# A change to a kernel

A Trainium2 kernel in raw Bass. Each change is traced through the code before it is run; then its result is given, and at the end why.

## The inputs

From the reference program:

~~~python
kernel_name = 'mk_gnn_resnorm_d2_gnn_r8_b397a4'
~~~

The reference program's inputs, by name, type and shape:

~~~text
x: float32 [2500, 256]
src: int32 [80000]
dst: int32 [80000]
edge_attr_64: float32 [80000, 64]
edge_type_8: int32 [80000]
L0_gnn_basis: float32 [4, 256, 256]
L0_gnn_comp: float32 [8, 4]
L0_gnn_loop_weight: float32 [256, 256]
L0_gnn_bias_param: float32 [256]
L1_gnn_W1: float32 [320, 256]
L1_gnn_b1: float32 [256]
L1_gnn_W2: float32 [256, 256]
L1_gnn_b2: float32 [256]
L1_gnn_Wg: float32 [320, 256]
L1_gnn_bg: float32 [256]
L1_gnn_gamma: float32 [256]
L1_gnn_beta: float32 [256]
~~~

## The kernel

This version passes the check below. Parts that the changes do not touch are left out, as marked.

~~~python
from contextlib import ExitStack
import concourse.bass as bass
from concourse import mybir
F32 = mybir.dt.float32
F32R = mybir.dt.float32r
I32 = mybir.dt.int32
ALU = mybir.AluOpType
ACT = mybir.ActivationFunctionType
# ... lines 9 to 14 stand in the diff
def build(nc, x, xT, src, dst, etype, edge_T, basis, comp, loop_w, bias0,
          W1, b1, W2, b2, Wg, bg, gamma, beta, out):
    N, D = x.shape
    G = src.shape[0]
    TILES = G * GROUP
    DE = edge_T.shape[0]
    NB, NR = basis.shape[0], comp.shape[0]
    C = D // P
    NT = N // NODE_TILE
    PAIRS = G // 2
    NWIN = 2 * -(-N // (2 * WIN))
    NPAD = NWIN * WIN
    KB = C * NB
    assert G % 2 == 1 and NT * NODE_TILE == N and NT % 2 == 0 and 2 * DE == P and KB == 8
    GE = GROUP * P
    h_table = nc.dram_tensor("node_table", [N, 2 * D], F32, kind="Internal").ap()
    x1_dram = nc.dram_tensor("x1_rows", [N, D], F32, kind="Internal").ap()
    ctx = ExitStack()
    with ctx:
        def sb(name, shape, dt=F32):
            return ctx.enter_context(nc.sbuf_tensor(name, shape, dt))
        def sem(name):
            return ctx.enter_context(nc.semaphore(name))
        bank = [ctx.enter_context(nc.psum_tensor(f"bank{i}", [P, 512], F32)) for i in range(8)]
        ident = sb("ident", [P, P])
        iota = sb("iota", [P, NPAD])
        ones_r = sb("ones_r", [64, P], F32R)
# ... lines 42 to 48 stand in the diff
        base_row = sb("base_row", [1, P], I32)
        span_f = sb("span_f", [1, 2])
        span_i = sb("span_i", [1, 2], I32)
        basis_sb = sb("basis_sb", [P, KB, D])
        loop_sb = sb("loop_sb", [P, C, D])
# ... lines 54 to 61 left out
        w2 = sb("w2", [P, C, D])
        w2_hi = sb("w2_hi", [P, C, D], F32R)
        w2_lo = sb("w2_lo", [P, C, D], F32R)
        b2_two = sb("b2_two", [64, D])
        b2_r = sb("b2_r", [64, D], F32R)
# ... lines 67 to 88 stand in the diff
            size = 1
            for n in shape:
                size *= n
            cuts.append(cuts[-1] + size)
            assert cuts[-1] <= 4 * GROUP * D
            return rows_flat[:, cuts[-2]:cuts[-1]]
        stage = cut(2, KB, NODE_TILE).rearrange("p (q k n) -> p q k n", q=2, k=KB)
        table_s = cut(2, 2 * D).rearrange("p (q n) -> p q n", q=2)
        y = cut(2, D).rearrange("p (q n) -> p q n", q=2)
# ... lines 98 to 110 stand in the diff
        ext_ready, ext_turned, ext2_ready, span_ready, wide_ready, plan_wide, widest_ready, plan_ready = (
# ... lines 112 to 119 stand in the diff
        hot0_ready, whot_ready, sum0_ready, sum0_added, layer0_summed = (
            sem("hot0_ready"), sem("whot_ready"), sem("sum0_ready"), sem("sum0_added"), sem("layer0_summed"))
        node_in = [sem(f"node_in{q}") for q in range(2)]
        staged, mixed, mix_used, y_ready, stats_ready, var_ready, std_ready, rstd_ready = (
            sem("staged"), sem("mixed"), sem("mix_used"), sem("y_ready"), sem("stats_ready"), sem("var_ready"),
            sem("std_ready"), sem("rstd_ready"))
        x1_ready, x1_turned, x1T_ready = sem("x1_ready"), sem("x1_turned"), sem("x1T_ready")
        table_mm, table_ready = sem("table_mm"), sem("table_ready")
        x1_out, table_out = [sem(f"x1_out{q}") for q in range(2)], [sem(f"table_out{q}") for q in range(2)]
# ... lines 129 to 141 stand in the diff
            sem(f"f_{s}") for s in ("sum", "stats", "var", "std", "rstd", "norm", "scaled", "shifted", "res"))
        out_ready, passed = sem("out_ready"), sem("passed")
# ... lines 144 to 156 stand in the diff
            with eng.Fori(1, NT // 2 - 1) as i:
                step(0, 2 * i, i)
                step(1, 2 * i + 1, i)
# ... lines 160 to 176 stand in the diff
                return None
            return 2 * i + (k - lag) // GROUP, ((k - lag) // GROUP) % 2
        def settle(eng):
            eng.sem_inc(passed, 1)
        def nodes(n):
            return bass.ds(n * NODE_TILE, NODE_TILE)
# ... lines 183 to 197 stand in the diff
            def node_tile(q, n, i):
                sp.wait_ge(x1_ready, n + 1)
                sp.dma_start(x1_dram[nodes(n), :], x1_s[0:NODE_TILE, q, :]).then_inc(x1_out[q], 16)
                if not (static(n) and n >= NT - 2):
                    sp.wait_ge(mixed, n + 1)
                    sp.wait_ge(mix_used, n + 1)
                    load_nodes(q, n + 2)
                sp.wait_ge(table_ready, n + 1)
                sp.dma_start(h_table[nodes(n), :], table_s[0:NODE_TILE, q, :]).then_inc(table_out[q], 16)
            load_nodes(0, 0)
            load_nodes(1, 1)
# ... lines 209 to 224 stand in the diff
                sp.dma_start(x_s[0:NODE_TILE, q, :], x1_dram[nodes(n), :]).then_inc(x1_in[q], 16)
            def out_tile(q, n, i):
                sp.wait_ge(out_ready, n + 1)
                sp.dma_start(out[nodes(n), :], x1_s[0:NODE_TILE, q, :]).then_inc(out_done[q], 16)
                if not (static(n) and n >= NT - 2):
                    load_x1(q, n + 2)
            sp.wait_ge(mix_used, NT)
            load_x1(0, 0)
            load_x1(1, 1)
            node_pairs(sp, out_tile)
            for q in range(2):
                sp.wait_ge(out_done[q], 16 * (NT // 2))
# ... lines 237 to 270 stand in the diff
                return v.rearrange("(o n) -> o n", o=1).to_broadcast([P, n])
            for to, at in [
                (basis_sb[:, 0:NB, :], basis[:, 0:P, :].rearrange("b p n -> p b n")),
                (basis_sb[:, NB:KB, :], basis[:, P:D, :].rearrange("b p n -> p b n")),
# ... lines 275 to 298 left out
            def node_tile(q, n, i):
                act.wait_ge(var_ready, n + 1)
                act.activation(std[0:NODE_TILE, q, :], mv[0:NODE_TILE, q, 1:2], ACT.Sqrt,
                               bias=eps[0:NODE_TILE, 0:1]).then_inc(std_ready, 1)
# ... lines 303 to 308 left out
                act.activation(x1T[:, q, :, :].rearrange("p c n -> p (c n)"), bank[2 + q][:, 0:C * NODE_TILE],
                               ACT.Copy).then_inc(x1T_ready, 1)
# ... lines 311 to 313 left out
            def split_hi(g, q, i):
                act.wait_ge(edge_in[q], 32 * (i + 1))
                if not (static(g) and g < 2):
# ... lines 317 to 336 stand in the diff
            def out_tile(q, n, i):
                for h in range(2):
                    act.wait_ge(f_var, 2 * n + 1 + h)
                    act.activation(std[0:NODE_TILE, q, :], mv[0:NODE_TILE, q, 1:2], ACT.Sqrt,
                                   bias=eps[0:NODE_TILE, 0:1]).then_inc(f_std, 1)
# ... lines 342 to 348 left out
        def _(pe):
            pe.wait_ge(ident_set, 1)
            pe.wait_ge(ext_ready, 2)
            for s in range(2):
                pe.transpose(bank[s][0:G, 0:P], ext[:, s, 0:G], ident[:, :]).then_inc(ext_turned, 1)
            pe.wait_ge(wide_ready, 2)
            for s in range(2):
# ... lines 356 to 379 stand in the diff
                    if first:
                        for w in range(2):
                            step(q, w, w, True)
                    with pe.Fori(1 if first else 0, windows // 2 - 1) as w:
                        for v in range(2):
# ... lines 385 to 391 stand in the diff
                layer0(NWIN)
            pe.wait_ge(weights_in, 16 * 15)
            def mix(q, n, i):
# ... lines 395 to 401 left out
                for c in range(C):
                    last = pe.matmul(bank[q][0:NODE_TILE, 0:D], xT_s[:, q, c, :], loop_sb[:, c, :],
                                     start=False, stop=(c == C - 1))
                last.then_inc(mixed, 1)
            def node_tile(q, n, i):
# ... lines 407 to 411 left out
                for c in range(C):
                    last = pe.transpose(bank[2 + q][:, c * NODE_TILE:(c + 1) * NODE_TILE],
                                        x1_s[0:NODE_TILE, q, c * P:(c + 1) * P], ident[0:NODE_TILE, 0:NODE_TILE])
                last.then_inc(x1_turned, 1)
# ... lines 416 to 418 left out
                for c in range(C):
                    last = pe.matmul(bank[4 + q][0:NODE_TILE, :], x1T[:, q, c, :], wx[:, c, :],
                                     start=(c == 0), stop=(c == C - 1))
                last.then_inc(table_mm, 1)
            mix(0, 0, 0)
# ... lines 424 to 448 stand in the diff
                        for c in range(C):
# ... lines 450 to 457 stand in the diff
                        to = bank[4 + two][:, 0:D]
# ... lines 459 to 484 stand in the diff
            with pe.Else():
                layer1(NWIN)
            def out_tile(q, n, i):
                pe.wait_ge(sum_staged, n + 1)
                if not (static(n) and n < 2):
                    pe.wait_ge(f_sum, n - 1)
                for c in range(C):
                    last = pe.transpose(bank[2 + q][0:NODE_TILE, c * P:(c + 1) * P], stage[:, q, c, :], ident[:, :])
                last.then_inc(sum_turned, 1)
            node_pairs(pe, out_tile)
        @block.vector
        def _(dve):
            dve.memset(zero[:, :], 0.0).then_inc(consts, 1)
            dve.memset(b2_two[:, :], 0.0).then_inc(consts, 1)
# ... lines 499 to 506 stand in the diff
            dve.tensor_reduce(ext[:, 0, 0:G], by_group, AX.X, ALU.min).then_inc(ext_ready, 1)
            dve.tensor_reduce(ext[:, 1, 0:G], by_group, AX.X, ALU.max).then_inc(ext_ready, 1)
            dve.wait_ge(ext_turned, 2)
            dve.tensor_reduce(ext2[0:G, 0:1], bank[0][0:G, 0:P], AX.X, ALU.min).then_inc(ext2_ready, 1)
            dve.tensor_reduce(ext2[0:G, 1:2], bank[1][0:G, 0:P], AX.X, ALU.max).then_inc(ext2_ready, 1)
            dve.wait_ge(ext2_ready, 2)
            dve.tensor_tensor(ext2[0:G, 2:3], ext2[0:G, 1:2], ext2[0:G, 0:1], ALU.subtract).then_inc(span_ready, 1)
            dve.wait_ge(span_ready, 1)
            dve.tensor_copy(ext_wide[0:G, 0, :], ext2[0:G, 0:1].to_broadcast([G, P])).then_inc(wide_ready, 1)
            dve.tensor_copy(ext_wide[0:G, 1, :], ext2[0:G, 2:3].to_broadcast([G, P])).then_inc(wide_ready, 1)
            dve.wait_ge(plan_wide, 2)
            dve.tensor_copy(base_row[0:1, 0:G], bank[2][0:1, 0:G]).then_inc(plan_ready, 1)
            dve.tensor_reduce(span_f[0:1, 0:1], bank[3][0:1, 0:G], AX.X, ALU.max).then_inc(widest_ready, 1)
# ... lines 520 to 526 stand in the diff
            widest = dve.value_load(span_i[0:1, 0:1], min_val=0, max_val=N)
            dve.wait_ge(sums_zero, KB + C)
# ... lines 529 to 538 stand in the diff
            def layer0(windows):
                def comp_of_edges(q, g):
                    dve.tensor_tensor(
                        type_hot[:, :, :],
                        typ_f[:, bass.ds(g * GROUP, GROUP)].rearrange("p (j o) -> p j o", o=1).to_broadcast([P, GROUP, NR]),
                        iota[:, 0:NR].rearrange("p (o r) -> p o r", o=1).to_broadcast([P, GROUP, NR]),
                        ALU.is_equal).then_inc(type_hot_ready, 1)
                    dve.wait_ge(type_hot_ready, g + 1)
                    shape = [P, GROUP, NB, NR]
                    dve.tensor_tensor(
                        comp_prod[:, :, :, :],
                        type_hot[:, :, :].rearrange("p j (o r) -> p j o r", o=1).to_broadcast(shape),
                        comp_T[:, :, :].rearrange("p (o b) r -> p o b r", o=1).to_broadcast(shape),
                        ALU.mult).then_inc(comp_prod_ready, 1)
                    dve.wait_ge(comp_prod_ready, g + 1)
# ... lines 554 to 560 stand in the diff
                    shape = [P, GROUP, NB, WIN]
                    dve.tensor_tensor(
                        whot[:, slot, :, :, :],
                        hot[:, slot, :, :].rearrange("p j (o w) -> p j o w", o=1).to_broadcast(shape),
                        comp_e[:, q, :, :].rearrange("p j (b o) -> p j b o", o=1).to_broadcast(shape),
                        ALU.mult).then_inc(whot_ready, 1)
                def add(slot, s, base):
                    dve.wait_ge(sum0_ready, s + 1)
                    if not (static(s) and s == 0):
                        dve.wait_ge(sum0_added, s)
                    to = sumT0[:, :, bass.ds(base, WIN)]
                    dve.tensor_tensor(to, to, bank[6 + slot][:, 0:KB * WIN].rearrange("p (k w) -> p k w", k=KB),
                                      ALU.add).then_inc(sum0_added, 1)
                def release_rows():
# ... lines 575 to 604 stand in the diff
                layer0(1)
            with dve.Else():
                layer0(NWIN)
# ... lines 608 to 610 left out
            dve.tensor_copy(w2_hi[:, :, :], w2[:, :, :]).then_inc(w_hi, 1)
            dve.tensor_copy(b2_r[:, :], b2_two[:, :]).then_inc(w_hi, 1)
            dve.wait_ge(w_hi, 3)
            dve.tensor_tensor(we_lo[:, :], we[:, :], we_hi[:, :].bitcast(F32), ALU.subtract).then_inc(split_w, 2)
            dve.tensor_tensor(w2_lo[:, :, :], w2[:, :, :], w2_hi[:, :, :].bitcast(F32), ALU.subtract).then_inc(split_w, 2)
            dve.tensor_tensor(b2_r[32:33, :], b2_two[32:33, :], b2_r[32:33, :].bitcast(F32),
                              ALU.subtract).then_inc(split_w, 2)
# ... lines 618 to 637 left out
            def node_tile(q, n, i):
# ... lines 639 to 647 left out
                dve.tensor_tensor(table_s[0:T, q, :], bank[4 + q][0:T, :], bx_bc[0:T, :], ALU.add).then_inc(table_ready, 1)
            mixed_rows(0, 0, 0)
            node_pairs(dve, node_tile)
            def split_lo(g, q):
                dve.wait_ge(edge_hi, g + 1)
                dve.tensor_tensor(edge_r[DE:P, q, :], edge_f[DE:P, q, :], edge_r[DE:P, q, :].bitcast(F32),
                                  ALU.subtract).then_inc(edge_split, 1)
            def layer1(windows):
                split_lo(0, 0)
# ... lines 657 to 712 stand in the diff
            with dve.If(widest < WIN):
                layer1(1)
            with dve.Else():
                layer1(NWIN)
            def out_tile(q, n, i):
                dve.wait_ge(sum_turned, n + 1)
                dve.wait_ge(x1_in[q], 16 * (i + 1))
                dve.tensor_tensor(y[0:T, q, :], bank[2 + q][0:T, 0:D], x_s[0:T, q, :], ALU.add).then_inc(f_sum, 1)
# ... lines 721 to 739 left out
def kernel(x, src, dst, edge_attr_64, edge_type_8, L0_gnn_basis, L0_gnn_comp, L0_gnn_loop_weight,
# ... lines 741 to 746 left out
    N, D = x.shape
# ... lines 748 to 755 left out
        "dst": laid(np.asarray(dst).reshape(tiles, P).T),
        "etype": laid(np.asarray(edge_type_8).reshape(tiles, P).T),
# ... lines 758 to 770 left out
~~~

## The check

Each version is built for the chip and then run in the instruction-level simulator with its race detector on. The run must end, and the outputs must be finite and agree with the reference within bounds. A version can fail by a data race, a semaphore race, a deadlock, NaN or inf, wrong values, a read of memory that it has not written, or a refusal by the build. The simulator fills memory that was never written with NaN and refuses most reads of bytes that still belong to an earlier tile. The race detector takes semaphore waits and drains, with what follows from them, as order. Queue order serves between TensorE's matmuls and transposes, except in the row-tile case below; on another engine it does not order a compute instruction's write after an earlier compute instruction's read, whatever the distance. It also counts as data races, when nothing orders them, two engines on one PSUM bank and 32-partition quadrant, reads included; two matmuls from different row tiles of one tiling mode into one bank and quadrant; and two Pool instructions in which different Q7 cores both read or both write the same 16 partitions, the cores being counted from each operand's start partition. A wait on an engine's compute instruction covers its earlier compute instructions. Most reads of SBUF or PSUM bytes last written under another tensor's name are refused, padding included.

## Change 1, to the kernel above

~~~diff
--- before.py
+++ after.py
@@ -9,6 +9,7 @@
 AX = mybir.AxisListType
 P = 128
 GROUP = 5
+RING0 = 4
 WIN = 32
 NODE_TILE = 125
 EPS = 1e-5
@@ -42,7 +43,7 @@
         zero = sb("zero", [P, 1])
         dst_f = sb("dst_f", [P, TILES])
         typ_f = sb("typ_f", [P, TILES])
-        src_slot = sb("src_slot", [P, 2, GROUP], I32)
+        src_slot = sb("src_slot", [P, RING0, GROUP], I32)
         ext = sb("ext", [P, 2, P])
         ext2 = sb("ext2", [P, 4])
         ext_wide = sb("ext_wide", [P, 2, P])
@@ -67,22 +68,36 @@
         gamma_bc = sb("gamma_bc", [P, D])
         beta_bc = sb("beta_bc", [P, D])
         rows = sb("rows", [P, 2 * GROUP, 2 * D])
-        sumT0 = sb("sumT0", [P, KB, NPAD])
         sumT1 = sb("sumT1", [P, C, NPAD])
-        type_hot = sb("type_hot", [P, GROUP, NR])
-        comp_prod = sb("comp_prod", [P, GROUP, NB, NR])
-        comp_e = sb("comp_e", [P, 2, GROUP, NB])
         hot = sb("hot", [P, 2, GROUP, WIN])
-        whot = sb("whot", [P, 2, GROUP, NB, WIN])
+        hot_r = sb("hot_r", [P, 2, GROUP, WIN], F32R)
+        xT_s = sb("xT_s", [P, 2, C, NODE_TILE])
+        x_s = sb("x_s", [P, 2, D])
+        stats = sb("stats", [P, 2, 6])
+        mv = sb("mv", [P, 2, 2])
+        std = sb("std", [P, 2, 1])
+        rstd = sb("rstd", [P, 2, 1])
+        eps = sb("eps", [P, 1])
+        ctx0 = ExitStack()
+        with ctx0:
+            def sb0(name, shape, dt=F32):
+                return ctx0.enter_context(nc.sbuf_tensor(name, shape, dt))
+            sumT0 = sb0("sumT0", [P, KB, NPAD])
+            iota_i = sb0("iota_i", [P, NPAD], I32)
+            dst_i = sb0("dst_i", [P, TILES], I32)
+            typ_i = sb0("typ_i", [P, TILES], I32)
+            type_hot = sb0("type_hot", [P, GROUP, NR])
+            comp_prod = sb0("comp_prod", [P, GROUP, NB, NR])
+            comp_e = sb0("comp_e", [P, 2, GROUP, NB])
+            whot = sb0("whot", [P, 2, GROUP, NB, WIN])
         edge_f = sb("edge_f", [P, 2, GE])
         edge_r = sb("edge_r", [P, 2, GE], F32R)
-        h_hi = sb("h_hi", [P, 2, D], F32R)
-        h_lo = sb("h_lo", [P, 2, D], F32R)
-        msg = sb("msg", [P, 2 * GROUP, D])
-        iota_i = msg[:, :, :].rearrange("p t n -> p (t n)").bitcast(I32)
-        edge_words = edge_f[:, :, :].rearrange("p q n -> p (q n)").bitcast(I32)
-        dst_i, typ_i = edge_words[:, 0:TILES], edge_words[:, TILES:2 * TILES]
-        assert NPAD == 2 * GROUP * D and 2 * TILES <= 2 * GE
+        h_hi = sb("h_hi", [P, GROUP, D], F32R)
+        h_lo = sb("h_lo", [P, GROUP, D], F32R)
+        msg = sb("msg", [P, GROUP, D])
+        msg_hi = sb("msg_hi", [P, 2 * GROUP, D], F32R)
+        msg_lo = sb("msg_lo", [P, 2 * GROUP, D], F32R)
+        sum_rows = sb("sum_rows", [WIN, D])
         rows_flat = rows[:, :, :].rearrange("p t n -> p (t n)")
         cuts = [0]
         def cut(*shape):
@@ -98,13 +113,6 @@
         y2 = cut(2, D).rearrange("p (q n) -> p q n", q=2)
         x1_s = cut(2, D).rearrange("p (q n) -> p q n", q=2)
         x1T = cut(2, C, NODE_TILE).rearrange("p (q c n) -> p q c n", q=2, c=C)
-        xT_s = sb("xT_s", [P, 2, C, NODE_TILE])
-        x_s = sb("x_s", [P, 2, D])
-        stats = sb("stats", [P, 2, 6])
-        mv = sb("mv", [P, 2, 2])
-        std = sb("std", [P, 2, 1])
-        rstd = sb("rstd", [P, 2, 1])
-        eps = sb("eps", [P, 1])
         ident_set, iota_set, consts = sem("ident_set"), sem("iota_set"), sem("consts")
         edges_in, weights_in, b2_in = sem("edges_in"), sem("weights_in"), sem("b2_in")
         pool_zeroed, floats_ready, iota_ready = sem("pool_zeroed"), sem("floats_ready"), sem("iota_ready")
@@ -112,8 +120,8 @@
             sem("ext_ready"), sem("ext_turned"), sem("ext2_ready"), sem("span_ready"), sem("wide_ready"),
             sem("plan_wide"), sem("widest_ready"), sem("plan_ready"))
         sums_zero, comp_turned, split_w, w_hi = sem("sums_zero"), sem("comp_turned"), sem("split_w"), sem("w_hi")
-        src0_in = [sem(f"src0_in{q}") for q in range(2)]
-        x_in = [sem(f"x_in{q}") for q in range(2)]
+        src0_in = [sem(f"src0_in{q}") for q in range(RING0)]
+        x_in = [sem(f"x_in{q}") for q in range(RING0)]
         x_used = sem("x_used")
         type_hot_ready, comp_prod_ready, comp_e_ready = (
             sem("type_hot_ready"), sem("comp_prod_ready"), sem("comp_e_ready"))
@@ -129,13 +137,15 @@
         src1_in = [sem(f"src1_in{q}") for q in range(2)]
         edge_in = [sem(f"edge_in{q}") for q in range(2)]
         edge_hi, edge_split = sem("edge_hi"), sem("edge_split")
-        row_in = [sem(f"row_in{q}") for q in range(2)]
+        row_in = [sem(f"row_in{q}") for q in range(2 * GROUP)]
         z_ready, pre_ready, gate_ready, turned = (
             sem("z_ready"), sem("pre_ready"), sem("gate_ready"), sem("turned"))
         hi_ready, lo_ready, core_ready, msg_ready = (
             sem("hi_ready"), sem("lo_ready"), sem("core_ready"), sem("msg_ready"))
-        hot1_ready, sum1_ready, sum1_added, layer1_summed = (
-            sem("hot1_ready"), sem("sum1_ready"), sem("sum1_added"), sem("layer1_summed"))
+        msg_hi_ready, msg_lo_ready = sem("msg_hi_ready"), sem("msg_lo_ready")
+        hot1_ready, sum1_ready, sum1_kept, sum1_turned, sum1_added, layer1_summed = (
+            sem("hot1_ready"), sem("sum1_ready"), sem("sum1_kept"), sem("sum1_turned"), sem("sum1_added"),
+            sem("layer1_summed"))
         x1_in = [sem(f"x1_in{q}") for q in range(2)]
         sum_staged, sum_turned = sem("sum_staged"), sem("sum_turned")
         f_sum, f_stats, f_var, f_std, f_rstd, f_norm, f_scaled, f_shifted, f_res = (
@@ -144,13 +154,14 @@
         out_done = [sem(f"out_done{q}") for q in range(2)]
         def static(v):
             return isinstance(v, int)
-        def pairs(eng, step):
-            step(0, 0, 0)
-            step(1, 1, 0)
-            with eng.Fori(1, PAIRS) as i:
-                step(0, 2 * i, i)
-                step(1, 2 * i + 1, i)
-            step(0, G - 1, PAIRS)
+        def rounds(eng, ring, step):
+            for q in range(ring):
+                step(q, q, 0)
+            with eng.Fori(1, G // ring) as i:
+                for q in range(ring):
+                    step(q, ring * i + q, i)
+            for q in range(G % ring):
+                step(q, G - G % ring + q, G // ring)
         def node_pairs(eng, step):
             step(0, 0, 0)
             step(1, 1, 0)
@@ -160,17 +171,18 @@
             step(0, NT - 2, NT // 2 - 1)
             step(1, NT - 1, NT // 2 - 1)
         def ticks(eng, tick):
-            for k in range(2 * GROUP):
-                tick(k, 0)
-            with eng.Fori(1, PAIRS) as i:
+            for i in range(2):
                 for k in range(2 * GROUP):
                     tick(k, i)
-            for k in range(2 * GROUP):
+            with eng.Fori(2, PAIRS) as i:
+                for k in range(2 * GROUP):
+                    tick(k, i)
+            for k in range(3 * GROUP):
                 tick(k, PAIRS)
         def tile_at(k, i, lag):
             if static(i) and not 0 <= 2 * GROUP * i + k - lag < TILES:
                 return None
-            return 2 * GROUP * i + (k - lag), (k - lag) % (2 * GROUP), (k - lag) % 2
+            return 2 * GROUP * i + (k - lag), (k - lag) % (2 * GROUP), (k - lag) % GROUP, (k - lag) % 2
         def group_at(k, i, lag):
             at = tile_at(k, i, lag)
             if at is None or (k - lag) % GROUP:
@@ -183,15 +195,15 @@
         block = ctx.enter_context(nc.Block())
         @block.sync
         def _(sp):
-            sp.dma_start(dst_i, dst).then_inc(edges_in, 16)
-            sp.dma_start(typ_i, etype).then_inc(edges_in, 16)
+            sp.dma_start(dst_i[:, :], dst).then_inc(edges_in, 16)
+            sp.dma_start(typ_i[:, :], etype).then_inc(edges_in, 16)
             sp.dma_start(comp_bc[:, :],
                          comp.rearrange("(o r) b -> o (r b)", o=1).to_broadcast([P, NR * NB])).then_inc(edges_in, 16)
             def load_src0(q, g, i):
-                if not (static(g) and g < 2):
+                if not (static(g) and g < RING0):
                     sp.wait_ge(x_in[q], 16 * GROUP * i)
                 sp.dma_start(src_slot[:, q, :], src[g, :, :]).then_inc(src0_in[q], 16)
-            pairs(sp, load_src0)
+            rounds(sp, RING0, load_src0)
             def load_nodes(q, n):
                 sp.dma_start(xT_s[:, q, :, :], xT[:, :, nodes(n)]).then_inc(node_in[q], 16)
                 sp.dma_start(x_s[0:NODE_TILE, q, :], x[nodes(n), :]).then_inc(node_in[q], 16)
@@ -209,16 +221,15 @@
             node_pairs(sp, node_tile)
             def load_edges(q, g, i):
                 if not (static(g) and g < 2):
-                    sp.wait_ge(row_in[q], 16 * GROUP * i)
+                    for j in range(GROUP):
+                        sp.wait_ge(row_in[q * GROUP + j], 16 * i)
                 sp.dma_start(src_slot[:, q, :], src[g, :, :]).then_inc(src1_in[q], 16)
                 if not (static(g) and g < 2):
                     sp.wait_ge(edge_split, g - 1)
                 for half in range(2):
                     sp.dma_start(edge_f[half * DE:(half + 1) * DE, q, :],
                                  edge_T[:, bass.ds(g * GE, GE)]).then_inc(edge_in[q], 16)
-            sp.wait_ge(x_in[0], 16 * GROUP * (PAIRS + 1))
-            sp.wait_ge(x_in[1], 16 * GROUP * PAIRS)
-            pairs(sp, load_edges)
+            rounds(sp, 2, load_edges)
             for q in range(2):
                 sp.wait_ge(x1_out[q], 16 * (NT // 2))
             def load_x1(q, n):
@@ -237,34 +248,47 @@
         @block.gpsimd
         def _(pool):
             pool.memset(ident[:, :], 0.0).then_inc(pool_zeroed, 1)
-            pool.iota(iota_i, [[1, NPAD]], base=0, channel_multiplier=0).then_inc(iota_set, 1)
+            pool.iota(iota_i[:, :], [[1, NPAD]], base=0, channel_multiplier=0).then_inc(iota_set, 1)
             pool.wait_ge(pool_zeroed, 1)
             pool.affine_select(out=ident[:, :], in_=ident[:, :], compare_op=ALU.not_equal, fill=1.0,
                                base=0, pattern=[[-1, P]], channel_multiplier=1).then_inc(ident_set, 1)
+            x_slots = rows[:, :, :].rearrange("p t (h n) -> p (t h) n", h=2)
             def gather_x(q, g, i):
                 pool.wait_ge(src0_in[q], 16 * (i + 1))
-                if not (static(g) and g < 2):
-                    pool.wait_ge(x_used, g - 1)
-                settle(pool)
+                if not (static(g) and g < RING0):
+                    pool.wait_ge(x_used, g - (RING0 - 1))
+                    settle(pool)
                 for j in range(GROUP):
                     pool.indirect_dma_start(
-                        out=rows[:, q * GROUP + j, 0:D], out_offset=None, in_=x,
+                        out=x_slots[:, q * GROUP + j, :], out_offset=None, in_=x,
                         in_offset=bass.IndirectOffsetOnAxis(ap=src_slot[:, q, j:j + 1], axis=0)).then_inc(x_in[q], 16)
-            pairs(pool, gather_x)
-            def gather_rows(q, g, i):
-                pool.wait_ge(src1_in[q], 16 * (i + 1))
-                if not (static(g) and g < 2):
-                    pool.wait_ge(msg_ready, GROUP * (g - 1))
-                settle(pool)
-                for j in range(GROUP):
-                    pool.indirect_dma_start(
-                        out=rows[:, q * GROUP + j, :], out_offset=None, in_=h_table,
-                        in_offset=bass.IndirectOffsetOnAxis(ap=src_slot[:, q, j:j + 1], axis=0)).then_inc(row_in[q], 16)
+            rounds(pool, RING0, gather_x)
             for q in range(2):
                 pool.wait_ge(table_out[q], 16 * (NT // 2))
                 pool.wait_ge(x1_out[q], 16 * (NT // 2))
-            pool.wait_ge(x_used, G)
-            pairs(pool, gather_rows)
+            def gather_row(k, i, lag):
+                t, ten, five, _ = tile_at(k, i, lag)
+                if at := group_at(k, i, lag):
+                    pool.wait_ge(src1_in[at[1]], 16 * (i + (k - lag) // (2 * GROUP) + 1))
+                    settle(pool)
+                if not (static(t) and t < 2 * GROUP):
+                    pool.wait_ge(msg_ready, t - (2 * GROUP - 1))
+                    settle(pool)
+                pool.indirect_dma_start(
+                    out=rows[:, ten, :], out_offset=None, in_=h_table,
+                    in_offset=bass.IndirectOffsetOnAxis(ap=src_slot[:, ten // GROUP, five:five + 1], axis=0)
+                ).then_inc(row_in[ten], 16)
+            def tick(k, i):
+                if tile_at(k, i, -GROUP):
+                    gather_row(k, i, -GROUP)
+                if at := tile_at(k, i, 6):
+                    t, ten, five, _ = at
+                    pool.wait_ge(msg_hi_ready, t + 1)
+                    pool.tensor_tensor(msg_lo[:, ten, :], msg[:, five, :], msg_hi[:, ten, :].bitcast(F32),
+                                       ALU.subtract).then_inc(msg_lo_ready, 1)
+            for t in range(GROUP):
+                gather_row(t, 0, 0)
+            ticks(pool, tick)
         @block.scalar
         def _(act):
             def row(v, n):
@@ -317,20 +341,47 @@
                     act.wait_ge(z_ready, GROUP * (g - 1))
                 act.activation(edge_r[:, q, :], edge_f[:, q, :], ACT.Copy).then_inc(edge_hi, 1)
             split_hi(0, 0, 0)
-            def tick(k, i):
-                if at := group_at(k, i, -3):
-                    split_hi(*at, i + (k + 3) // (2 * GROUP))
-                if at := tile_at(k, i, 0):
-                    t, ten, two = at
-                    act.wait_ge(pre_ready, t + 1)
-                    act.activation(rows[:, ten, D:2 * D], rows[:, ten, D:2 * D], ACT.Sigmoid).then_inc(gate_ready, 1)
-                if at := tile_at(k, i, 1):
-                    t, ten, two = at
-                    act.wait_ge(turned, t + 1)
-                    if not (static(t) and t < 2):
-                        act.wait_ge(core_ready, t - 1)
-                    act.activation(h_hi[:, two, :], bank[2 + two][:, 0:D], ACT.Relu).then_inc(hi_ready, 1)
-            ticks(act, tick)
+            widest = act.value_load(span_i[0:1, 0:1], min_val=0, max_val=N)
+            def layer1(windows):
+                def keep(s):
+                    act.wait_ge(sum1_ready, s + 1)
+                    if not (static(s) and s == 0):
+                        act.wait_ge(sum1_turned, s)
+                    act.activation(sum_rows[:, :], bank[6][0:WIN, 0:D], ACT.Copy).then_inc(sum1_kept, 1)
+                def tick(k, i):
+                    if at := group_at(k, i, -3):
+                        split_hi(*at, i + (k + 3) // (2 * GROUP))
+                    if at := tile_at(k, i, 1):
+                        t, ten, _, _ = at
+                        act.wait_ge(pre_ready, t + 1)
+                        act.activation(rows[:, ten, D:2 * D], rows[:, ten, D:2 * D], ACT.Sigmoid).then_inc(gate_ready, 1)
+                    if at := tile_at(k, i, 5):
+                        t, ten, five, _ = at
+                        if (at := group_at(k, i, 5)) and not (static(at[0]) and at[0] < 2):
+                            act.wait_ge(sum1_ready, (at[0] - 1) * windows)
+                        act.wait_ge(msg_ready, t + 1)
+                        act.activation(msg_hi[:, ten, :], msg[:, five, :], ACT.Copy).then_inc(msg_hi_ready, 1)
+                    if at := tile_at(k, i, 1):
+                        t, _, five, two = at
+                        act.wait_ge(turned, t + 1)
+                        if not (static(t) and t < GROUP):
+                            act.wait_ge(core_ready, t - (GROUP - 1))
+                        act.activation(h_hi[:, five, :], bank[2 + two][:, 0:D], ACT.Relu).then_inc(hi_ready, 1)
+                    if windows == 1:
+                        if at := group_at(k, i, 12):
+                            keep(at[0])
+                    elif at := group_at(k, i, 11):
+                        g, q = at
+                        settle(act)
+                        if static(g) and g == 0:
+                            keep(0)
+                        with act.Fori(1 if static(g) and g == 0 else 0, windows) as w:
+                            keep(g * windows + w)
+                ticks(act, tick)
+            with act.If(widest < WIN):
+                layer1(1)
+            with act.Else():
+                layer1(NWIN)
             act.wait_ge(layer1_summed, 1)
             def stage_sum1(q, n):
                 act.activation(stage[:, q, 0:C, :], sumT1[:, :, nodes(n)], ACT.Copy).then_inc(sum_staged, 1)
@@ -356,24 +407,23 @@
                 pe.matmul(bank[2 + s][:, 0:G], ext_wide[0:G, s, :], ident[0:G, 0:G]).then_inc(plan_wide, 1)
             pe.wait_ge(plan_ready, 2)
             widest = pe.value_load(span_i[0:1, 0:1], min_val=0, max_val=N)
-            def group_sums(rhs, lhs, to, width):
-                for c in range(C):
-                    for j in range(GROUP):
-                        last = pe.matmul(to[:, c * width:(c + 1) * width], lhs(j, c), rhs(j),
-                                         start=(j == 0), stop=(j == GROUP - 1))
-                return last
+            x_slots = rows[:, :, :].rearrange("p t (h n) -> p (t h) n", h=2)
             def layer0(windows):
                 def step(q, slot, s, first):
                     pe.wait_ge(whot_ready, s + 1)
                     if not first:
                         pe.wait_ge(sum0_added, s - 1)
-                    return group_sums(lambda j: whot[:, slot, j, :, :].rearrange("p b w -> p (b w)"),
-                                      lambda j, c: rows[:, q * GROUP + j, c * P:(c + 1) * P],
-                                      bank[6 + slot], NB * WIN).then_inc(sum0_ready, 1)
+                    for c in range(C):
+                        for j in range(GROUP):
+                            last = pe.matmul(bank[6 + slot][:, c * NB * WIN:(c + 1) * NB * WIN],
+                                             x_slots[:, q * GROUP + j, c * P:(c + 1) * P],
+                                             whot[:, slot, j, :, :].rearrange("p b w -> p (b w)"),
+                                             start=(j == 0), stop=(j == GROUP - 1))
+                    last.then_inc(sum0_ready, 1)
                 def group(q, g, i):
                     pe.wait_ge(x_in[q], 16 * GROUP * (i + 1))
                     if windows == 1:
-                        step(q, q, g, static(g) and g < 2)
+                        step(q, q % 2, g, static(g) and g < 2)
                         return
                     first = static(g) and g == 0
                     settle(pe)
@@ -385,7 +435,7 @@
                             step(q, v, g * windows + 2 * w + v, False)
                     step(q, 0, g * windows + windows - 2, False)
                     step(q, 1, g * windows + windows - 1, False)
-                pairs(pe, group)
+                rounds(pe, RING0, group)
             with pe.If(widest < WIN):
                 layer0(1)
             with pe.Else():
@@ -424,25 +474,37 @@
             node_pairs(pe, node_tile)
             pe.wait_ge(split_w, 6)
             def layer1(windows):
-                def step(q, slot, s, first):
+                def sums(q, slot, s):
                     pe.wait_ge(hot1_ready, s + 1)
-                    if not first:
-                        pe.wait_ge(sum1_added, s - 1)
-                    return group_sums(lambda j: hot[:, slot, j, :],
-                                      lambda j, c: msg[:, q * GROUP + j, c * P:(c + 1) * P],
-                                      bank[6 + slot], WIN).then_inc(sum1_ready, 1)
+                    if not (static(s) and s == 0):
+                        pe.wait_ge(sum1_kept, s)
+                    for j in range(GROUP):
+                        for part in (msg_hi, msg_lo):
+                            last = pe.matmul(bank[6][0:WIN, 0:D], hot_r[:, slot, j, :], part[:, q * GROUP + j, :],
+                                             start=(j == 0 and part is msg_hi),
+                                             stop=(j == GROUP - 1 and part is msg_lo))
+                    last.then_inc(sum1_ready, 1)
+                def turn(s):
+                    pe.wait_ge(sum1_kept, s + 1)
+                    if not (static(s) and s == 0):
+                        pe.wait_ge(sum1_added, s)
+                    settle(pe)
+                    for c in range(C):
+                        last = pe.transpose(bank[7][:, c * WIN:(c + 1) * WIN], sum_rows[:, c * P:(c + 1) * P],
+                                            ident[0:WIN, 0:WIN])
+                    last.then_inc(sum1_turned, 1)
                 def tick(k, i):
                     if at := tile_at(k, i, 0):
-                        t, ten, two = at
+                        t, ten, five, two = at
                         if at := group_at(k, i, 0):
                             pe.wait_ge(edge_split, at[0] + 1)
                         if not (static(t) and t < 2):
                             pe.wait_ge(pre_ready, t - 1)
-                        lhs = edge_r[:, ten // GROUP, (ten % GROUP) * P:(ten % GROUP + 1) * P]
+                        lhs = edge_r[:, ten // GROUP, five * P:(five + 1) * P]
                         pe.matmul(bank[two][:, :], lhs, we_hi[:, :], start=True, stop=False)
                         pe.matmul(bank[two][:, :], lhs, we_lo[:, :], start=False, stop=True).then_inc(z_ready, 1)
                     if at := tile_at(k, i, 1):
-                        t, ten, two = at
+                        t, ten, _, two = at
                         pe.wait_ge(pre_ready, t + 1)
                         if not (static(t) and t < 2):
                             pe.wait_ge(lo_ready, t - 1)
@@ -450,8 +512,8 @@
                             last = pe.transpose(bank[2 + two][:, c * P:(c + 1) * P],
                                                 rows[:, ten, c * P:(c + 1) * P], ident[:, :])
                         last.then_inc(turned, 1)
-                    if at := tile_at(k, i, 2):
-                        t, ten, two = at
+                    if at := tile_at(k, i, 3):
+                        t, _, five, two = at
                         pe.wait_ge(lo_ready, t + 1)
                         if not (static(t) and t < 2):
                             pe.wait_ge(msg_ready, t - 1)
@@ -459,26 +521,29 @@
                         pe.matmul(to, ones_r[:, :], b2_r[:, :], start=True, stop=False)
                         for c in range(C):
                             part = slice(c * P, (c + 1) * P)
-                            pe.matmul(to, h_hi[:, two, part], w2_hi[:, c, :], start=False, stop=False)
-                            pe.matmul(to, h_hi[:, two, part], w2_lo[:, c, :], start=False, stop=False)
-                            last = pe.matmul(to, h_lo[:, two, part], w2_hi[:, c, :], start=False, stop=(c == C - 1))
+                            pe.matmul(to, h_hi[:, five, part], w2_hi[:, c, :], start=False, stop=False)
+                            pe.matmul(to, h_hi[:, five, part], w2_lo[:, c, :], start=False, stop=False)
+                            last = pe.matmul(to, h_lo[:, five, part], w2_hi[:, c, :], start=False, stop=(c == C - 1))
                         last.then_inc(core_ready, 1)
-                    if at := group_at(k, i, 8):
+                    if at := group_at(k, i, 11):
                         g, q = at
-                        pe.wait_ge(msg_ready, GROUP * (g + 1))
+                        pe.wait_ge(msg_lo_ready, GROUP * (g + 1))
                         if windows == 1:
-                            step(q, q, g, static(g) and g < 2)
+                            sums(q, q, g)
                         else:
+                            settle(pe)
                             first = static(g) and g == 0
-                            settle(pe)
                             if first:
-                                for w in range(2):
-                                    step(q, w, w, True)
-                            with pe.Fori(1 if first else 0, windows // 2 - 1) as w:
+                                sums(q, 0, 0)
+                                turn(0)
+                                sums(q, 1, 1)
+                                turn(1)
+                            with pe.Fori(1 if first else 0, windows // 2) as w:
                                 for v in range(2):
-                                    step(q, v, g * windows + 2 * w + v, False)
-                            step(q, 0, g * windows + windows - 2, False)
-                            step(q, 1, g * windows + windows - 1, False)
+                                    sums(q, v, g * windows + 2 * w + v)
+                                    turn(g * windows + 2 * w + v)
+                    if windows == 1 and (at := group_at(k, i, 13)):
+                        turn(at[0])
                 ticks(pe, tick)
             with pe.If(widest < WIN):
                 layer1(1)
@@ -499,8 +564,8 @@
             dve.memset(ones_r[:, :].bitcast(F32), 1.0).then_inc(consts, 1)
             dve.memset(eps[:, :], EPS).then_inc(consts, 1)
             dve.wait_ge(edges_in, 48)
-            dve.tensor_copy(dst_f[:, :], dst_i).then_inc(floats_ready, 1)
-            dve.tensor_copy(typ_f[:, :], typ_i).then_inc(floats_ready, 1)
+            dve.tensor_copy(dst_f[:, :], dst_i[:, :]).then_inc(floats_ready, 1)
+            dve.tensor_copy(typ_f[:, :], typ_i[:, :]).then_inc(floats_ready, 1)
             dve.tensor_copy(comp_T[:, :, :], comp_bc[:, :].rearrange("p (r b) -> p b r", r=NR)).then_inc(comp_turned, 1)
             dve.wait_ge(floats_ready, 2)
             by_group = dst_f[:, :].rearrange("p (g j) -> p g j", j=GROUP)
@@ -520,7 +585,7 @@
             dve.wait_ge(widest_ready, 1)
             dve.tensor_copy(span_i[0:1, 0:1], span_f[0:1, 0:1]).then_inc(plan_ready, 1)
             dve.wait_ge(iota_set, 1)
-            dve.tensor_copy(iota[:, :], iota_i).then_inc(iota_ready, 1)
+            dve.tensor_copy(iota[:, :], iota_i[:, :]).then_inc(iota_ready, 1)
             dve.wait_ge(iota_ready, 1)
             dve.wait_ge(comp_turned, 1)
             dve.wait_ge(plan_ready, 2)
@@ -529,10 +594,10 @@
             def base_of(g):
                 at = base_row[0:1, g:g + 1] if static(g) else base_row[0:1, bass.ds(g, 1)]
                 return dve.value_load(at, min_val=0, max_val=NPAD - WIN)
-            def make_hot(slot, g, base, ready):
+            def make_hot(to, g, base, ready):
                 shape = [P, GROUP, WIN]
                 return dve.tensor_tensor(
-                    hot[:, slot, :, :],
+                    to,
                     dst_f[:, bass.ds(g * GROUP, GROUP)].rearrange("p (j o) -> p j o", o=1).to_broadcast(shape),
                     iota[:, bass.ds(base, WIN)].rearrange("p (o w) -> p o w", o=1).to_broadcast(shape),
                     ALU.is_equal).then_inc(ready, 1)
@@ -554,7 +619,7 @@
                     dve.tensor_reduce(comp_e[:, q, :, :], comp_prod[:, :, :, :], AX.X, ALU.add).then_inc(comp_e_ready, 1)
                     dve.wait_ge(comp_e_ready, g + 1)
                 def weigh(q, slot, g, s, base, first):
-                    make_hot(slot, g, base, hot0_ready)
+                    make_hot(hot[:, slot, :, :], g, base, hot0_ready)
                     dve.wait_ge(hot0_ready, s + 1)
                     if not first:
                         dve.wait_ge(sum0_ready, s - 1)
@@ -575,30 +640,30 @@
                     dve.sem_inc(x_used, 1)
                 if windows == 1:
                     def group(q, g, i):
-                        comp_of_edges(q, g)
-                        weigh(q, q, g, g, base_of(g), static(g) and g < 2)
+                        comp_of_edges(q % 2, g)
+                        weigh(q % 2, q % 2, g, g, base_of(g), static(g) and g < 2)
                         if not (static(g) and g == 0):
-                            add(1 - q, g - 1, base_of(g - 1))
+                            add(1 - q % 2, g - 1, base_of(g - 1))
                             release_rows()
-                    pairs(dve, group)
-                    add(0, G - 1, base_of(G - 1))
+                    rounds(dve, RING0, group)
+                    add((G - 1) % 2, G - 1, base_of(G - 1))
                     release_rows()
                 else:
                     def group(q, g, i):
-                        comp_of_edges(q, g)
+                        comp_of_edges(q % 2, g)
                         settle(dve)
                         first = static(g) and g == 0
                         if first:
                             for w in range(2):
-                                weigh(q, w, g, w, w * WIN, True)
+                                weigh(0, w, g, w, w * WIN, True)
                                 add(w, w, w * WIN)
                         with dve.Fori(1 if first else 0, windows // 2) as w:
                             for v in range(2):
                                 s = g * windows + 2 * w + v
-                                weigh(q, v, g, s, (2 * w + v) * WIN, False)
+                                weigh(q % 2, v, g, s, (2 * w + v) * WIN, False)
                                 add(v, s, (2 * w + v) * WIN)
                         release_rows()
-                    pairs(dve, group)
+                    rounds(dve, RING0, group)
                 dve.wait_ge(sum0_added, G * windows)
                 dve.sem_inc(layer0_summed, 1)
             with dve.If(widest < WIN):
@@ -657,56 +722,55 @@
                 def hot1(slot, g, s, base, first):
                     if not first:
                         dve.wait_ge(sum1_ready, s - 1)
-                    make_hot(slot, g, base, hot1_ready)
-                def add(slot, s, base):
-                    dve.wait_ge(sum1_ready, s + 1)
+                    make_hot(hot_r[:, slot, :, :], g, base, hot1_ready)
+                def add(s, base):
+                    dve.wait_ge(sum1_turned, s + 1)
                     if not (static(s) and s == 0):
                         dve.wait_ge(sum1_added, s)
                     to = sumT1[:, :, bass.ds(base, WIN)]
-                    dve.tensor_tensor(to, to, bank[6 + slot][:, 0:C * WIN].rearrange("p (c w) -> p c w", c=C),
+                    dve.tensor_tensor(to, to, bank[7][:, 0:C * WIN].rearrange("p (c w) -> p c w", c=C),
                                       ALU.add).then_inc(sum1_added, 1)
                 def tick(k, i):
                     if at := group_at(k, i, -2):
                         split_lo(*at)
                     if at := tile_at(k, i, 0):
-                        t, ten, two = at
-                        if at := group_at(k, i, 0):
-                            dve.wait_ge(row_in[at[1]], 16 * GROUP * (i + 1))
+                        t, ten, _, two = at
+                        dve.wait_ge(row_in[ten], 16 * (i + 1))
                         dve.wait_ge(z_ready, t + 1)
                         dve.tensor_tensor(rows[:, ten, :], bank[two][:, :], rows[:, ten, :], ALU.add).then_inc(pre_ready, 1)
-                    if at := tile_at(k, i, 1):
-                        t, ten, two = at
+                    if at := tile_at(k, i, 2):
+                        t, _, five, two = at
                         dve.wait_ge(hi_ready, t + 1)
-                        dve.scalar_tensor_tensor(out=h_lo[:, two, :], in0=bank[2 + two][:, 0:D], scalar=0.0,
-                                                 in1=h_hi[:, two, :].bitcast(F32), op0=ALU.max,
+                        dve.scalar_tensor_tensor(out=h_lo[:, five, :], in0=bank[2 + two][:, 0:D], scalar=0.0,
+                                                 in1=h_hi[:, five, :].bitcast(F32), op0=ALU.max,
                                                  op1=ALU.subtract).then_inc(lo_ready, 1)
-                    if at := tile_at(k, i, 2):
-                        t, ten, two = at
-                        if (at := group_at(k, i, 2)) and not (static(at[0]) and at[0] < 2):
-                            dve.wait_ge(sum1_ready, (at[0] - 1) * windows)
+                    if at := tile_at(k, i, 4):
+                        t, ten, five, two = at
+                        if not (static(t) and t < GROUP):
+                            dve.wait_ge(msg_lo_ready, t - (GROUP - 1))
                         dve.wait_ge(gate_ready, t + 1)
                         dve.wait_ge(core_ready, t + 1)
-                        dve.tensor_tensor(msg[:, ten, :], rows[:, ten, D:2 * D], bank[4 + two][:, 0:D],
+                        dve.tensor_tensor(msg[:, five, :], rows[:, ten, D:2 * D], bank[4 + two][:, 0:D],
                                           ALU.mult).then_inc(msg_ready, 1)
                     if windows == 1:
-                        if at := group_at(k, i, 7):
+                        if at := group_at(k, i, 10):
                             g, q = at
                             hot1(q, g, g, base_of(g), static(g) and g < 2)
-                        if at := group_at(k, i, 9):
-                            g, q = at
-                            add(q, g, base_of(g))
-                    elif at := group_at(k, i, 8):
+                        if at := group_at(k, i, 14):
+                            add(at[0], base_of(at[0]))
+                    elif at := group_at(k, i, 11):
                         g, q = at
+                        settle(dve)
                         first = static(g) and g == 0
                         if first:
                             for w in range(2):
                                 hot1(w, g, w, w * WIN, True)
-                                add(w, w, w * WIN)
+                                add(w, w * WIN)
                         with dve.Fori(1 if first else 0, windows // 2) as w:
                             for v in range(2):
                                 s = g * windows + 2 * w + v
                                 hot1(v, g, s, (2 * w + v) * WIN, False)
-                                add(v, s, (2 * w + v) * WIN)
+                                add(s, (2 * w + v) * WIN)
                 ticks(dve, tick)
                 dve.wait_ge(sum1_added, G * windows)
                 dve.sem_inc(layer1_summed, 1)
~~~

### Trace

1. Hunks in diff order.
 - `RING0 = 4`; `src_slot` grows to four slots.
 - `xT_s`, `x_s`, `stats` to `eps` move up; `sumT0`, `iota_i`, `dst_i`, `typ_i`, `type_hot`, `comp_prod`, `comp_e`, `whot` go into `ctx0`, closed before `edge_f`, `edge_r`, `h_hi`, `h_lo`, `msg`, `msg_hi`, `msg_lo`, `sum_rows`; `hot_r` is new.
 - Semaphores: `src0_in`, `x_in` four each; `row_in` ten; `msg_hi_ready`, `msg_lo_ready`, `sum1_kept`, `sum1_turned` new.
 - `rounds` replaces `pairs`; `ticks` has two static trips and a 15-tick tail; `tile_at` returns four values.
 - Sync: load loops, `x_in` waits removed.
 - Pool: `x_slots`, per-tile `gather_row`, `msg_lo`.
 - Scalar: `value_load`, lags, `msg_hi`, `keep`.
 - Tensor: `sums` into bank 6, `turn` into bank 7, lags.
 - Vector: `q % 2`, lags, `hot_r`, `add` from bank 7.

2. Sizes. The removed assert `NPAD == 2 * GROUP * D` held, and `D` is 256 (C = 2), so NPAD = 2560. `ctx0` takes 81920 + 10240 + 5120 + about 1 KB, near 98 KB, plus 8·TILES. The later tensors take 5·5120 + 2·10240 + 1024 = 47104 bytes, under that. The rest is near 97 KB with estimated hidden weights, so the peak is near 195 KB plus TILES terms, against about 208 KiB that the Trainium skill's SBUF page calls usable. Enough slack remains.

3. Does a write to the overlay meet a late `ctx0` access? The first overlay writer is SP's `edge_f` DMA, issued after `node_pairs(sp, node_tile)`, which ends with `sp.wait_ge(table_ready, n + 1)` for the last n. That count follows staging of `sumT0`, the mix matmuls and, before them, `layer0_summed` after `sum0_added` reached `G * windows`. `whot` reads precede `sum0_ready`; `dst_i` and `iota_i` reads precede `floats_ready` and `iota_ready`, both waited on. ACT writes `edge_r` after `edge_in`, everything else follows. Each new tensor is written whole per slice before its read: `edge_f` by two half DMAs, `msg_hi` before `msg_lo`, `sum_rows` by `keep`. Closed, under their own names.

4. Does removing SP's final `x_in` waits leave `src_slot` slots 0 and 1 racing with gathers? PE's group waits `16 * GROUP * (i + 1)` on every group, including the G % 4 tail, and `table_ready` depends on all those sums. Gathers have finished. Likewise for Pool's removed `x_used, G`, since `table_out` follows it.

5. Ring of four. g = 0..3 static, then g = 4i + q, then the tail. g = 4 reuses slot 0: `wait_ge(x_used, 1)` means group 0 released after its sums. g = 7 waits 4. `x_slots` has 20 slots, q·5 + j reaching 19. Parity of g equals q % 2, and G - 1 is even, matching `add((G - 1) % 2, ...)`. An `x_in[q]` round holds 80 increments, and the next round cannot start before PE consumed them. SP's wait of 80·i precedes the index load that permits round i. The now conditional `settle` for g < 4 leaves the `src0_in` wait itself in place.

6. Tick coverage. T = 10i + k; last tile is 10·PAIRS + 4. In the loop's last trip lag -5 at k = 9 gives 10·PAIRS + 4, in bounds. The tail reaches k = 14: lag 14 hits group G - 1 exactly; lag 6 finishes at k = 10. At i = 2 the smallest tile is 20 - 14 = 6, and lag 14 group starts are 10 and 15 (g = 2, 3), so treating nonstatic groups as g >= 2 is right.

7. Pool and row slots. Tile t waits `msg_ready >= t - 9`, meaning tile t - 10 was multiplied, after its gate and transpose. `row_in[ten]` has one DMA of 16 per round; DVE waits 16(i+1). `src1_in`: k = 5 gives (5+5)//10 = 1, waiting for round i + 1, tile 10i + 10; k = 0 gives round i, q = 1. Both right. SP overwrites a `src_slot` only after all five `row_in` of the prior round. No semaphore value is met ambiguously.

8. Message chain. Is `msg[five]` overwritten early? DVE waits `msg_lo_ready >= t - 4`, tile t - 5, whose `msg_lo` followed `msg_hi`. `msg_hi[ten]` for group g waits `sum1_ready >= (g - 1) * windows`, so sums of g - 2 are done; those waited for `msg_lo`. Pool's `msg_lo[ten]` inherits this through `msg_hi_ready`. `h_hi[five]` waits `core_ready >= t - 4`; `h_lo` inherits it through `hi_ready`. Closed.

9. Deadlock in one window, middle T: PE z(T) needs `pre` T-2; transpose T-1 needs pre T-1; core T-3 needs lo T-3 (DVE tick T-1) and msg T-5 (tick T-1). DVE lo T-2 needs ACT tick T-1; msg T-4 needs core from PE tick T-1 and `msg_lo` of T-9 from pool tick T-3. ACT msg_hi T-5 needs DVE tick T-1. Sums at 5g+11 need pool tick 5g+10 and hot at 5g+10; keep at 5g+12, turn at 5g+13, add at 5g+14. Every dependency points to an earlier tick, except z(T) to pre(T), which comes first on DVE. No cycle.

10. Many windows: `sums`, `keep`, `turn`, `hot1` and `add` all run at lag 11 at the end of their tick, after that tick's tile work, with windows iterations each; group 0 peels 2 on PE and DVE and 1 on ACT, then loops to the same total. PE `sums(s)` waits kept s; ACT keep s waits turned s; `turn(s)` waits kept s+1 and added s. It advances.

11. PSUM. Bank 6 is written by PE on partitions 0:32 and read by ACT; the next sum waits `sum1_kept`. Bank 7 is read by DVE; the next turn waits `sum1_added`. Accumulation starts only on the first hi product; no second group shares bank 6. Transposes give [128, 32] at c·32, matching `(c w)`. Banks 2+two: relu, then lo, then retranspose after `lo_ready`.

12. Operand legality. `sums` uses F32R on both sides, produced as F32R by DVE, ACT and Pool. Pool reads SBUF only, starting at partition 0. Would Pool's F32R output be refused? The Trainium skill does not say so, and the printed lines show nothing against it. ACT's `value_load` of `span_i` follows `edge_in`, hence the plan.

13. No fault was found. The riskiest new access is the overlay write into freed `ctx0` bytes, closed by `sp.wait_ge(table_ready, n + 1)`; second is Pool's F32R write. The forecast is a pass.

Verdict before the run: it passes the check (chance of passing: 77 in 100).

### Result

The version passed the check.

## Why change 1 passed

A near version read memory that it had not written, or went out of bounds:

~~~text
RuntimeError: Attempt to read data for sbuf tensor sumT0 (id: 40) accessed memory that's potentially conflicting with
  - x_s (line 36, 
~~~

From that version to this one:

~~~diff
--- before.py
+++ after.py
@@ -72,4 +72,11 @@
         hot = sb("hot", [P, 2, GROUP, WIN])
         hot_r = sb("hot_r", [P, 2, GROUP, WIN], F32R)
+        xT_s = sb("xT_s", [P, 2, C, NODE_TILE])
+        x_s = sb("x_s", [P, 2, D])
+        stats = sb("stats", [P, 2, 6])
+        mv = sb("mv", [P, 2, 2])
+        std = sb("std", [P, 2, 1])
+        rstd = sb("rstd", [P, 2, 1])
+        eps = sb("eps", [P, 1])
         ctx0 = ExitStack()
         with ctx0:
@@ -107,11 +114,4 @@
         x1_s = cut(2, D).rearrange("p (q n) -> p q n", q=2)
         x1T = cut(2, C, NODE_TILE).rearrange("p (q c n) -> p q c n", q=2, c=C)
-        xT_s = sb("xT_s", [P, 2, C, NODE_TILE])
-        x_s = sb("x_s", [P, 2, D])
-        stats = sb("stats", [P, 2, 6])
-        mv = sb("mv", [P, 2, 2])
-        std = sb("std", [P, 2, 1])
-        rstd = sb("rstd", [P, 2, 1])
-        eps = sb("eps", [P, 1])
         ident_set, iota_set, consts = sem("ident_set"), sem("iota_set"), sem("consts")
         edges_in, weights_in, b2_in = sem("edges_in"), sem("weights_in"), sem("b2_in")
@@ -489,4 +489,5 @@
                     if not (static(s) and s == 0):
                         pe.wait_ge(sum1_added, s)
+                    settle(pe)
                     for c in range(C):
                         last = pe.transpose(bank[7][:, c * WIN:(c + 1) * WIN], sum_rows[:, c * P:(c + 1) * P],
~~~

The change lets later tensors reuse the bytes of the `ctx0` tensors, so everything allocated after that block must stay unwritten until layer 0 has finished with them. The place most easily broken is the node buffers. SP issues `load_nodes(0, 0)` and `load_nodes(1, 1)` right after `rounds(sp, RING0, load_src0)`, with no wait on `layer0_summed`, while Vector may still be adding into `sumT0`.

The passing version allocates `xT_s`, `x_s`, `stats`, `mv`, `std`, `rstd` and `eps` above `ctx0 = ExitStack()`, so they share no byte with `sumT0`. The near version differs by declaring them after `x1T`, beyond the block; it also lacks `settle(pe)` in `turn`, which allocates nothing and cannot make this overlap. Counting from the start of `sumT0`, 47104 bytes of later tensors and 2000 of `xT_s` put `x_s` near byte 49104, inside the 81920 bytes of `sumT0`. The message names this pair, `sumT0` and `x_s`; which read of `sumT0` was refused is not shown, likely Vector's add or the staging. The rule is the check's: most reads of SBUF or PSUM bytes last written under another tensor's name are refused.

What still overlays `sumT0` starts with `edge_f`, and SP loads that after `sp.wait_ge(table_ready, n + 1)` for the last tile. Before the change no tensor overlaid `sumT0`.

On a chip. No chip run of this version is shown, and a pass in the simulator leaves that open.

The trace in hindsight. The forecast was right. Step 3 decided it, but it closed only the remaining overlay, `edge_f` onward. Step 1 saw that `xT_s` and its neighbours "move up", and no step asked why; that placement is what the near run shows to matter.

Step 9 is false in "Every dependency points to an earlier tick, except z(T) to pre(T)": Scalar's Relu of tile T-1 also waits for `turned` from the transpose of T-1, both at lag 1. It makes no cycle, since that transpose needs only earlier-tick results.

Step 2's "near 97 KB" rests on a guess about left-out weights; the chain from `table_ready` to `layer0_summed` in steps 3 and 4 rests partly on left-out lines. The pass settles the build's space and Pool's F32R output.

To carry over. When buffers are freed so that later allocations reuse their bytes, list every tensor declared after the freed block and check that its first write, DMA prefetches included, waits for the last read of the old one.
